# A change to a kernel

A Trainium2 kernel in raw Bass. Each change is traced through the code before it is run; then its result is given, and at the end why.

## The inputs

From the reference program:

~~~python
kernel_name = 'mk_prb_d2_jaxref_r8_f5b2c4'
~~~

The reference program's inputs, by name, type and shape:

~~~text
L0_attn_x: float32 [16, 256, 128]
L0_attn_Wq: float32 [128, 128]
L0_attn_Wk: float32 [128, 128]
L0_attn_Wv: float32 [128, 128]
L0_attn_Wo: float32 [128, 128]
L0_ffn_Wg: float32 [128, 8]
L0_ffn_bg: float32 [8]
L0_ffn_W1: float32 [8, 128, 512]
L0_ffn_b1: float32 [8, 512]
L0_ffn_W2: float32 [8, 512, 128]
L0_ffn_b2: float32 [8, 128]
L1_attn_w_qkv: float32 [128, 384]
L1_attn_w_proj: float32 [128, 128]
L1_attn_b_proj: float32 [128]
L1_ffn_W_r: float32 [128, 128]
L1_ffn_W_k: float32 [128, 128]
L1_ffn_W_v: float32 [128, 128]
L1_ffn_mu_r: float32 [128]
L1_ffn_mu_k: float32 [128]
~~~

## The kernel

This version passes the check below. Parts that the changes do not touch are left out, as marked.

~~~python
import functools
from contextlib import ExitStack
import numpy as np
import concourse.bass as bass
from concourse import mybir
P = 128
D = 128
H, DH = 16, 8
B, T = 16, 256
TOK = B * T
NT = TOK // P
GT = 4
NG = NT // GT
NE, HID, TOPK = 8, 512, 2
# ... lines 15 to 22 left out
for _name, _n in (("ident", P), ("head_mask", P + H), ("cos", 2 * DH), ("sin", 2 * DH), ("first", NE),
# ... lines 24 to 28 left out
def constant_table():
# ... lines 30 to 34 left out
    put("ident", row == col)
# ... lines 36 to 38 left out
    put("head_mask", np.concatenate([row // DH == col // DH, row // DH == np.arange(H)[None, :]], 1))
    put("iota", col + 0 * row)
    half = DH // 2
# ... lines 42 to 44 left out
    for name, a in (("cos", np.concatenate([cos, cos], 1)), ("sin", np.concatenate([sin, -sin], 1))):
        put(name, a.reshape(2, P, DH).transpose(1, 0, 2).reshape(P, -1))
# ... lines 47 to 53 left out
def build(nc, x_in, Wq, Wk, Wv, Wo, Wg, bg, W1, b1, W2, b2, w_qkv, w_proj, b_proj, W_r, W_k, W_v,
# ... lines 55 to 57 left out
    ALU, ACT, AX = mybir.AluOpType, mybir.ActivationFunctionType, mybir.AxisListType
    ds = bass.ds
    st = ExitStack()
    def sbuf(name, shape, dt=f32):
        return st.enter_context(nc.sbuf_tensor(name, shape, dt))
    def sem(name):
        return st.enter_context(nc.semaphore(name))
# ... lines 65 to 67 left out
    def const(name):
        lo, hi = CONSTS[name]
        return cst[:, lo:hi]
    def passing(name):
        lo, hi = CONSTS[name]
        return cq[:, lo - NKEPT:hi - NKEPT]
    ident = const("ident")
# ... lines 75 to 79 left out
    NQ = 3 * D + NE
    DA = D + H
    NW = 2 * D + DA
    qkv = sbuf("qkv", [P, NT * NW])
    qkv3 = qkv[:, :].rearrange("p (n c) -> p n c", c=NW)
# ... lines 85 to 90 left out
    w_in = sbuf("w_in", [P, NQ])
# ... lines 92 to 136 left out
    E9 = DH + 1
    HED = H * E9 * DH
    outer = [sbuf(f"outer{n}", [P, HED])[:, :] for n in range(2)]
    high = [sbuf(f"high{n}", [P, HED], f32r)[:, :] for n in range(3)]
    low = [sbuf(f"low{n}", [P, HED], f32r)[:, :] for n in range(3)]
    def kept(r, p):
        return 2 if r else p
# ... lines 144 to 151 stand in the diff
        return b[:, lo * NT * NE:(lo + n) * NT * NE]
    chosen = phi_all[:, 0:TOPK * (NT + 1) * NE // 2].bitcast(bf16).rearrange("p (k a e) -> p k a e", k=TOPK, e=NE)
    oh = chosen[:, :, 1:, :]
    lg, eqs = (routing(outer[1], n, 1).rearrange("p (a e) -> p a e", e=NE) for n in (2, 3))
    masked, behind = (routing(cq, n, 1).rearrange("p (a e) -> p a e", e=NE) for n in (0, 1))
    prod = routing(cq, 2, 2).rearrange("p (k a e) -> p k a e", k=TOPK, e=NE)
    NPRE = NE * (NT + 1)
# ... lines 159 to 170 left out
    BY_SCALAR = (2, 3, 4, 5)
    def valued(g):
        return sum(n in BY_SCALAR for n in range(g + 1)), sum(n not in BY_SCALAR for n in range(g + 1))
    rden = sbuf("rden", [P, 2 * H])[:, :].rearrange("p (t h) -> p t h", t=2)
    def row(n):
        return r32[:, n, :]
    late = sbuf("late", [P, 2 * D + 2 * P + 2 * H * E9])
# ... lines 178 to 183 stand in the diff
    gate_of_all = yT0[:, 0:NT * NE].rearrange("p (a e) -> p a e", e=NE)
    ps_all = st.enter_context(nc.psum_tensor("banks", [P, 8 * 512], f32))
    ps = [ps_all[:, n * 512:(n + 1) * 512] for n in range(8)]
    consts_in, passing_in, wts_in, late_in = sem("consts_in"), sem("passing_in"), sem("wts_in"), sem("late_in")
    x_loaded = [sem(f"x_loaded{g}") for g in range(NG)]
    w_late_in, w_late_ps, w_late_ready = sem("w_late_in"), sem("w_late_ps"), sem("w_late_ready")
    wT_ps, wT_ready = sem("wT_ps"), sem("wT_ready")
# ... lines 191 to 206 left out
    rope_ready, rot_ready, rot_last, exp_part, phi_parts, phi_ready = (
        sem("rope_ready"), sem("rot_ready"), sem("rot_last"), sem("exp_part"), sem("phi_parts"), sem("phi_ready"))
    xg_in = [sem(f"xg_in{n}") for n in range(NX)]
    w1_in = [sem(f"w1_in{n}") for n in range(NX)]
    w2_in = sem("w2_in")
    xgT_ps, xgT_ready, up_ps, gelu_ready = sem("xgT_ps"), sem("xgT_ready"), sem("up_ps"), sem("gelu_ready")
    down_ps, ye_ready = sem("down_ps"), sem("ye_ready")
    ye_out = [sem(f"ye_out{n}") for n in range(NX)]
    y_filled = sem("y_filled")
    high_ready, low_ready, low_third = sem("high_ready"), sem("low_ready"), sem("low_third")
    outer_ready, cum_ps, cq_ready, sums_ready, y_ready = (
# ... lines 218 to 223 stand in the diff
        return not isinstance(g, int) or g >= n
    def till(g, n):
        return not isinstance(g, int) or g <= n
    def moments(v, layer, g, n):
        for k in range(GT):
            last = nc.vector.bn_stats(stats[n][:, k, :], x_sb[:, ds(g * GT + k, 1), :])
        last.then_inc(ln_stats[layer], 1)
# ... lines 231 to 234 left out
    def deviation(pool, layer, g, n):
        pool.wait_ge(ln_mv[layer], g + 1)
        step = 3 * g - (layer == 0 and g > 0)
        nc.gpsimd.tensor_tensor(ve[n][:, :], mv[n][:, :, 1], eps4[:, :], ALU.add).then_inc(deviation_step[layer], 1)
# ... lines 239 to 243 left out
        nc.gpsimd.tensor_tensor(minus[n][:, :], mv[n][:, :, 0], rstd[n][:, :], ALU.mult).then_inc(deviation_step[layer], 1)
# ... lines 245 to 260 left out
    def normalise_first(v):
        v.wait_ge(deviation_step[0], 2)
        for k in range(GT):
            nc.vector.tensor_scalar(xn[0][:, k, :], x_sb[:, k, :], mv[0][:, k, 0:1], rstd[0][:, k:k + 1],
                                    ALU.subtract, ALU.mult).then_inc(xn_ready[0], 1)
    def keep_warm(n, bank=2):
        for _ in range(n):
            nc.tensor.matmul(ps[bank], zeros_bf[:, :], zeros_bf[:, :].unsqueeze(1).broadcast_to([P, 4, P]),
                             start=True, stop=True)
    def xT_first(pe):
        for h in range(2):
            for t in range(2):
                pe.wait_ge(xn_ready[0], 2 * h + t + 1)
                last = nc.tensor.transpose(ps[h][:, t * P:(t + 1) * P], xn[0][:, 2 * h + t, :], ident)
            last.then_inc(xT_ps, 1)
            keep_warm(1)
    def xT_tensor(pe, g, p):
        pe.wait_ge(xn_ready[0], g + GT)
        pe.wait_ge(xT_ready, max(g, 2))
        for k in range(GT):
            last = nc.tensor.transpose(ps[p][:, k * P:(k + 1) * P], xn[g % NB][:, k, :], ident)
# ... lines 282 to 286 left out
    def values1_half(pe, g, h, p):
# ... lines 288 to 290 left out
        for t in range(2):
            last = nc.tensor.matmul(ps[6 + h][:, t * NV:(t + 1) * NV], xT[p][:, 2 * h + t, :], w_in[:, 2 * D:NQ],
# ... lines 293 to 296 left out
    def queries1_tensor(pe, g, h, p):
        if g * 2 + h >= 3:
            pe.wait_ge(rope_ready, g * 2 + h - 2)
        for t in range(2):
            last = nc.tensor.matmul(qk_bank(g, h)[:, t * 2 * D:(t + 1) * 2 * D], xT[p][:, 2 * h + t, :], w_in[:, 0:2 * D],
                                    start=True, stop=True)
        last.then_inc(qk_ps, 1)
    def xT_first_scalar(act):
        for h in range(2):
            act.wait_ge(xT_ps, h + 1)
            nc.scalar.copy(xT[0][:, 2 * h:2 * h + 2, :].rearrange("p a b -> p (a b)"), ps[h][:, 0:2 * P]
                           ).then_inc(xT_ready, 1)
    def xT_scalar(act, g, p):
# ... lines 310 to 312 left out
        nc.scalar.copy(xT[p][:, :, :].rearrange("p a b -> p (a b)"), ps[p]).then_inc(xT_ready, 1)
    def values1_scalar(act, g, h):
        act.wait_ge(v_ps, g * 2 + h + 1)
        nc.scalar.copy(qkv3[:, ds(g * GT + 2 * h, 2), 2 * D:NQ],
                       ps[6 + h][:, 0:2 * NV].rearrange("p (t c) -> p t c", t=2)).then_inc(v_raw, 1)
    def by_position(name):
        return const(name).rearrange("p (t d) -> p t d", d=DH).unsqueeze(2).broadcast_to([P, 2, 2 * H, DH])
    def rope_products(v, g, h):
        v.wait_ge(qk_ps, g * 2 + h + 1)
        raw = qk_bank(g, h).rearrange("p (t h d) -> p t h d", t=2, d=DH)
        for name, a in (("cos", qkv3), ("sin", qk_exp)):
            last = nc.vector.tensor_tensor(a[:, ds(g * GT + 2 * h, 2), 0:2 * D].rearrange("p t (h d) -> p t h d", d=DH),
                                           raw, by_position(name), ALU.mult)
# ... lines 326 to 332 left out
    def place_biases(act):
        act.wait_ge(bias_rows, 16 * 18)
        nc.scalar.copy(bias[:, :], bias_raw).then_inc(bias_ready, 1)
    def rope_terms(g, f):
        half = DH // 2
        q = qkv3[:, ds(g * GT, GT), 0:2 * D].rearrange("p t (h d) -> p t h d", d=DH)
        e = qk_exp[:, ds(g * GT, GT), :].rearrange("p t (h d) -> p t h d", d=DH)
        return q[:, :, :, f * half:(f + 1) * half], e[:, :, :, (1 - f) * half:(2 - f) * half]
    def rope_sum(pool, g):
        pool.wait_ge(rope_ready, g * 2 + 2)
        for f in range(2):
            a, b = rope_terms(g, f)
            last = nc.gpsimd.tensor_tensor(a, a, b, ALU.add)
        last.then_inc(rot_ready, 1)
    BY_VECTOR = (NG - 2, NG - 1)
    def rope_sum_vector(v, g, f):
        v.wait_ge(rope_ready, g * 2 + 2)
        a, b = rope_terms(g, f)
        nc.vector.tensor_tensor(a, a, b, ALU.add).then_inc(rot_last, 1)
    def exp_relu(act, g):
        if g in BY_VECTOR:
            act.wait_ge(rot_last, 2 * BY_VECTOR.index(g) + 2)
        else:
            act.wait_ge(rot_ready, g + 1)
        nc.scalar.activation(qk_exp[:, ds(g * GT, GT), :], qkv3[:, ds(g * GT, GT), 0:2 * D], ACT.Exp).then_inc(exp_part, 1)
        if g < NG - 1:
            relu(act, g)
    def relu(act, g):
        act.wait_ge(exp_part, g + 1)
        q = qkv3[:, ds(g * GT, GT), 0:2 * D]
# ... lines 363 to 377 left out
    def turns_tensor(pe):
        pe.wait_ge(turn_key, 1)
        pe.wait_ge(v_raw, NG * 2)
        nc.tensor.matmul(ps[6][:, 0:NSP], ones_r[:, :].bitcast(f32), by_turn[:, 0, :], start=True, stop=True
# ... lines 382 to 387 left out
    READY_AT = (20, 25)
    SUMS_AT = tuple(1 + i * 33 // 16 + 2 * sum(i > n for n in READY_AT) for i in range(NT + 2))
# ... lines 390 to 398 left out
    def gather_y(pool, g, n):
        k, i = n // GT, g * GT + n % GT
        if n == 0:
            for m in range(NX):
                pool.wait_ge(ye_out[m], 16 * len(range(m, slots_till(g), NX)))
            pool.wait_ge(phi_ready, 2 * (g + 1))
# ... lines 405 to 413 left out
    def store(sp, base, s, at):
        j, n = slot(base, s), s % NX
        sp.wait_ge(ye_ready, j + 1)
        sp.dma_start(y_dram.rearrange("(s r) d -> s r d", r=P)[ds(at, 1), :, :].rearrange("a r d -> r (a d)"), ye[n][:, :]
# ... lines 418 to 425 left out
    def xg_transpose(pe, base, s):
# ... lines 427 to 430 left out
        batches = sum(at + 2 < j for at in Y_STEP)
        if batches:
            pe.wait_ge(yT_ready, batches)
        nc.tensor.transpose(ps[6][:, 0:P], xg[n][:, :], ident).then_inc(xgT_ps, 1)
    SLOT_BANKS = (4, 7, 3)
    def slot_bank(j):
        return ps[SLOT_BANKS[j % 3]]
    def up(pe, base, s):
# ... lines 439 to 443 left out
        for c in range(NC):
            last = nc.tensor.matmul(slot_bank(j)[:, c * P:(c + 1) * P], w1[n][:, c * P:(c + 1) * P], xgT[p][:, :],
                                    start=True, stop=True)
        last.then_inc(up_ps, 1)
    def down(pe, base, s, e):
        j, p = slot(base, s), s % 2
# ... lines 450 to 455 stand in the diff
                                    start=(c == 0), stop=(c == NC - 1))
        last.then_inc(down_ps, 1)
    def xgT_copy(act, base, s):
        j, p = slot(base, s), s % 2
        act.wait_ge(xgT_ps, j + 1)
        if from_(j, 2):
            act.wait_ge(up_ps, j - 1)
        nc.scalar.copy(xgT[p][:, :], ps[6][:, 0:P]).then_inc(xgT_ready, 1)
    def gelu(act, base, s, e):
        j, p = slot(base, s), s % 2
        act.wait_ge(up_ps, j + 1)
        if from_(j, 2):
            act.wait_ge(down_ps, j - 1)
        for c in range(NC):
            last = nc.scalar.activation(hidT[p][:, c, :], slot_bank(j)[:, c * P:(c + 1) * P], ACT.Gelu_apprx_tanh,
                                        bias=b1T[:, ds(e * NC + c, 1)])
        last.then_inc(gelu_ready, 1)
# ... lines 473 to 478 stand in the diff
    def some(base, s):
        return not isinstance(base, int) or 0 <= base + s < NS
    def expert_tensor(pe, base, s, expert, between=None, batch=None):
        if base + s == -1:
            up(pe, base, s + 1)
        if some(base, s + 2):
# ... lines 485 to 509 left out
    def phi(v, b, p):
        v.wait_ge(phi_parts, b // 2 + 1)
        nc.vector.scalar_tensor_tensor(out=phib[p][:, :, :], in0=qk_exp[:, ds(b * 2, 2), :], scalar=1.0,
                                       in1=qkv3[:, ds(b * 2, 2), 0:2 * D], op0=ALU.min, op1=ALU.add).then_inc(phi_ready, 1)
    def outer_of(r):
        return outer[r].rearrange("p (e h d) -> p e h d", e=E9, d=DH)
    def attn_keys(act, b, r, p):
        act.wait_ge(phi_ready, b + 1)
# ... lines 518 to 522 left out
        nc.scalar.copy(outer_of(r)[:, DH, :, :], phib[p][:, r, D:2 * D].rearrange("p (h d) -> p h d", d=DH)
                       ).then_inc(den_ready, 1)
    def attn_outer(v, b, r, p):
        k = phib[p][:, r, D:2 * D].rearrange("p (h d) -> p h d", d=DH)
        vv = qkv3[:, b * 2 + r, 2 * D:3 * D].rearrange("p (e h) -> p e h", h=H)
# ... lines 528 to 532 left out
        if r == 0:
            v.wait_ge(phi_ready, b + 1)
        nc.vector.tensor_tensor(outer_of(r)[:, 0:DH, :, :],
                                k.unsqueeze(1).broadcast_to([P, DH, H, DH]),
                                vv.unsqueeze(3).broadcast_to([P, DH, H, DH]), ALU.mult).then_inc(outer_ready, 1)
    def attn_high(act, b, r, p):
        i = b * 2 + r
# ... lines 540 to 546 stand in the diff
        n = kept(r, p)
        cols = slice(0, HED if b * 2 + r == 0 else THIRD)
        nc.vector.tensor_tensor(low[n][:, cols], outer[r][:, cols], high[n].bitcast(f32)[:, cols], ALU.subtract
                                ).then_inc(low_ready, 1)
    def attn_low_third(pool, i):
        b, r = i // 2, i % 2
        n = kept(r, b % 2)
        pool.wait_ge(high_ready, i + 1)
        if r == 1 and 1 <= b <= B - 2:
            pool.wait_ge(phi_ready, b + 2)
        pool.wait_ge(low_ready, i + 1)
        pool.wait_ge(cum_ps, i)
# ... lines 559 to 579 stand in the diff
        v.wait_ge(cum_ps, i + 1)
# ... lines 581 to 596 stand in the diff
    def attn_divide(v, b):
        v.wait_ge(rden_ready, b + 1)
        if from_(b, 1):
            v.wait_ge(yT_ps, b)
        nc.vector.scalar_tensor_tensor(out=y_tok.rearrange("p (t h e) -> p t h e", t=2, e=DH),
                                       in0=rden.unsqueeze(3).broadcast_to([P, 2, H, DH]), scalar=1.0 / EPS_DEN,
                                       in1=sums[:, :, :, 0:DH], op0=ALU.min, op1=ALU.mult).then_inc(y_ready, 1)
    def attn_transpose(pe, b):
# ... lines 605 to 607 left out
        if b % 2 == 0:
            nc.tensor.transpose(ps[6][:, 3 * P:4 * P], gate_row[:, b * NGR:(b + 2) * NGR], ident)
        for t in range(2):
            last = nc.tensor.transpose(ps[6][:, P + t * P:P + (t + 1) * P], y_tok[:, t * P:(t + 1) * P], ident)
        last.then_inc(yT_ps, 1)
    def attn_yT(act, b):
# ... lines 614 to 616 left out
        if b % 2 == 0:
            nc.scalar.copy(gT[:, :], ps[6][:, 3 * P:4 * P])
        nc.scalar.copy(yT0, ps[6][:, P:3 * P]).then_inc(yT_ready, 1)
    def attn_tokens_bank(pe):
        nc.tensor.matmul(ps[5][:, 0:2 * D], zeros_bf[:, :], zeros_bf[:, :].unsqueeze(1).broadcast_to([P, 2, P]),
                         start=True, stop=False, skip_group_check=True).then_inc(tokens_bank, 1)
    def attn_tokens(act, b):
# ... lines 624 to 627 left out
        nc.scalar.copy(ps[5][:, 0:2 * D].rearrange("p (t c) -> p t c", t=2), x_sb[:, 2 * b:2 * b + 2, :]
                       ).then_inc(tokens_put, 1)
    def attn_project(pe, b):
# ... lines 631 to 637 left out
        cols = slice(b % 2 * 2 * D, (b % 2 + 1) * 2 * D)
        nc.tensor.matmul(ps[5][:, 0:2 * D], gT[:, :], bias[:, cols], start=False, stop=True,
                         skip_group_check=True).then_inc(o_ps, 1)
    def attn_x(act, b):
        act.wait_ge(o_ps, b + 1)
        nc.scalar.copy(x_sb[:, 2 * b:2 * b + 2, :], ps[5][:, 0:2 * D].rearrange("p (t c) -> p t c", t=2)
                       ).then_inc(x_attn, 1)
    Y_STEP = [SUMS_AT[2 * b + 2] + 1 for b in range(B)]
    def steps(eng, expert_step, even, odd, first=None, second=None, third=None, last=None):
        for j in range(-2, SUMS_AT[-1] + 2):
            if first and j == SUMS_AT[0] - 2:
                first()
            between = None
            if j == SUMS_AT[0] - 2:
                between = second
            elif j == SUMS_AT[0] - 1:
                between = third
            elif j in SUMS_AT:
                between = functools.partial(even, SUMS_AT.index(j))
            elif j - 1 in SUMS_AT:
                between = functools.partial(odd, SUMS_AT.index(j - 1))
            elif last and j == SUMS_AT[NT] - 1:
                between = last
            expert_step(eng, 0, j, between=between, batch=Y_STEP.index(j) if j in Y_STEP else None)
    at = [0]
    def view(n):
        at[0] += n
        return qkv[:, at[0] - n:at[0]]
# ... lines 666 to 671 left out
    v_aug = view(GT * DA).rearrange("p (n c) -> p n c", c=DA)
    kvm = view(2 * DA).rearrange("p (b c) -> p b c", c=DA)
    rcp = view(GT * H).rearrange("p (n h) -> p n h", h=H)
# ... lines 675 to 679 left out
    assert at[0] <= NT * NW
    kv_bank = ps_all[:, 2 * 512:4 * 512].rearrange("p (n c) -> p n c", c=2 * D)
    nd_bank = ps_all[:, 6 * 512:8 * 512].rearrange("p (n c) -> p n c", c=256)
    y_in = [sem(f"y_in{g}") for g in range(NG)]
    x1_part, x1_tile = sem("x1_part"), sem("x1_tile")
    xT2_ps, xT2_ready, mu_x, mixed = sem("xT2_ps"), sem("xT2_ready"), sem("mu_x"), sem("mixed")
    q_ps, kv_ps, r_ps, kf_ps = sem("q_ps"), sem("kv_ps"), sem("r_ps"), sem("kf_ps")
# ... lines 687 to 693 stand in the diff
    out_done = [sem("out_done0"), sem("out_done1")]
    y1_half, yT1_half_ps, yT1_half, pr_half, res_half = (
        sem("y1_half"), sem("yT1_half_ps"), sem("yT1_half"), sem("pr_half"), sem("res_half"))
    pads, rest_last = sem("pads"), sem("rest_last")
    def x1_of(g):
        return x_sb[:, ds(g * GT, GT), :].rearrange("p a c -> p (a c)")
    def combine(v, g, lo=0, hi=GT):
        def part(n, k):
            i = g * GT + n
            return nc.vector.scalar_tensor_tensor(out=x_sb[:, i, :], in0=y_moe[:, i, k, :], scalar=sel[k][:, i:i + 1],
                                                  in1=x_sb[:, i, :], op0=ALU.mult, op1=ALU.add)
# ... lines 705 to 715 left out
    def xT2_transpose(pe, g):
# ... lines 717 to 719 left out
        else:
            pe.wait_ge(cq_ready, NT)
        if from_(g, 3):
            pe.wait_ge(yT1_ready, g - 2)
        for n in range(GT):
            last = nc.tensor.transpose(ps[1][:, n * P:(n + 1) * P], xn[g % NB][:, n, :], ident)
# ... lines 726 to 728 left out
    def xT2_copy(act, g, p):
# ... lines 730 to 733 left out
        nc.scalar.copy(xT2_of(p)[:, :, 1:T + 1], ps[1].rearrange("p (b t) -> p b t", t=T)).then_inc(xT2_ready, 1)
# ... lines 735 to 742 left out
    def mix(v, g, p):
        v.wait_ge(mu_x, g + 1)
        for m in range(2):
            t = mix_t[p][m].rearrange("p (b t) -> p b t", t=T)
            last = nc.vector.scalar_tensor_tensor(out=t, in0=xT2_of(p)[:, :, 0:T], scalar=one_mu[:, m:m + 1],
                                                  in1=t, op0=ALU.mult, op1=ALU.add)
        last.then_inc(mixed, 1)
# ... lines 750 to 756 stand in the diff
        v.wait_ge(qparts, g + 1)
        if from_(g, 1):
            v.wait_ge(nd_ps, g)
        nc.vector.scalar_tensor_tensor(out=phi_q, in0=e_q, scalar=1.0, in1=r_q, op0=ALU.min, op1=ALU.add
                                       ).then_inc(phiq_ready, 1)
    def square_keys(v, g):
        v.wait_ge(relu_ready, g + 1)
        if from_(g, 1):
# ... lines 765 to 771 stand in the diff
                                const("head_mask").unsqueeze(1).broadcast_to([P, 2, DA]), ALU.mult
                                ).then_inc(KV_ready, 1)
    def divide(v, g):
        v.wait_ge(nd_ps, g + 1)
        nc.vector.reciprocal(rcp, nd_bank[:, :, D:DA]).then_inc(rcp_ready, 1)
        v.wait_ge(rcp_ready, g + 1)
        if from_(g, 1):
            v.wait_ge(yT1_ps, g)
        nc.vector.tensor_tensor(y1.rearrange("p (n h d) -> p n h d", h=H, d=DH),
                                nd_bank[:, :, 0:D].rearrange("p n (h d) -> p n h d", d=DH),
                                rcp.unsqueeze(3).broadcast_to([P, GT, H, DH]), ALU.mult).then_inc(y1_ready, 1)
    def ffn(v, g, p):
# ... lines 784 to 787 left out
        nc.vector.scalar_tensor_tensor(out=res[p], in0=tanh_r, scalar=1.0, in1=ps[5], op0=ALU.add, op1=ALU.mult
                                       ).then_inc(ffn_ready, 1)
    def add_x1(pool, g, p):
        pool.wait_ge(ffn_ready, g + 1)
        nc.gpsimd.tensor_tensor(res[p], res[p], x1_of(g), ALU.add).then_inc(rest_ready, 1)
    def finish(v, g, p):
        v.wait_ge(rest_ready, g + 1)
        v.wait_ge(pr_ps, g + 1)
        nc.vector.tensor_tensor(res[p], ps[4], res[p], ALU.add).then_inc(res_ready, 1)
    def k_scalar(act, g):
# ... lines 798 to 804 stand in the diff
    def q_scalar(act, g):
        act.wait_ge(q_ps, g + 1)
        if from_(g, 1):
            act.wait_ge(phiq_ready, g)
        nc.scalar.activation(e_q, ps[7], ACT.Exp)
        nc.scalar.activation(r_q, ps[7], ACT.Relu).then_inc(qparts, 1)
    def yT1_copy(act, g):
# ... lines 812 to 814 left out
        nc.scalar.copy(yT1, ps[1]).then_inc(yT1_ready, 1)
# ... lines 816 to 824 left out
        nc.scalar.activation(tanh_r, ps[4], ACT.Tanh, scale=0.5).then_inc(tanh_ready, 1)
    def kv_tensor(pe, g, p):
# ... lines 827 to 829 left out
        else:
            pe.wait_ge(ye_ready, NS - 2)
            pe.wait_ge(cq_ready, NT)
# ... lines 833 to 836 left out
    def q_tensor(pe, g, p):
        if from_(g, 1):
            pe.wait_ge(y1_ready, g)
# ... lines 840 to 843 left out
    def y1_transpose(pe, g):
        pe.wait_ge(y1_ready, g + 1)
        pe.wait_ge(xT2_ready, min(g + 3, NG) if isinstance(g, int) else g + 3)
        for n in range(GT):
            last = nc.tensor.transpose(ps[1][:, n * P:(n + 1) * P], y1[:, n * P:(n + 1) * P], ident)
# ... lines 849 to 861 left out
    def keys_tensor(pe, g, p):
        if from_(g, 1):
            pe.wait_ge(ffn_ready, g)
        else:
            pe.wait_ge(x_attn, B)
        nc.tensor.matmul(ps[5], wT[:, 2, :], mix_t[p][1], start=True, stop=True).then_inc(kf_ps, 1)
    def project2_tensor(pe, g):
        pe.wait_ge(yT1_ready, g + 1)
        pe.wait_ge(tanh_ready, min(g + 2, NG) if isinstance(g, int) else g + 2)
        nc.tensor.matmul(ps[4], ones_r[:, :], bias[:, BIASP:NBIAS].unsqueeze(1).broadcast_to([P, GT, D]),
                         start=True, stop=False, skip_group_check=True)
        for n in range(GT):
            last = nc.tensor.matmul(ps[4][:, n * P:(n + 1) * P], yT1[:, n * P:(n + 1) * P], wproj[:, :],
                                    start=False, stop=(n == GT - 1), skip_group_check=True)
        last.then_inc(pr_ps, 1)
    def KV_tensor(pe, g):
# ... lines 878 to 884 stand in the diff
                last = nc.tensor.matmul(ps[0][:, b * 256:b * 256 + DA], phi_k[:, n * D:(n + 1) * D],
                                        v_aug[:, n, :], start=(r == 0), stop=(r == 1))
        last.then_inc(KV_ps, 1)
    def values_tensor(pe, g):
        pe.wait_ge(kact_ready, g + 1)
        for n in range(GT):
            last = nc.tensor.matmul(ps[5][:, n * P:(n + 1) * P], k_act[:, n * P:(n + 1) * P], wT[:, 3, :],
# ... lines 892 to 898 stand in the diff
        for n in range(GT):
            last = nc.tensor.matmul(nd_bank[:, n, 0:DA], phi_q[:, n * P:(n + 1) * P], kvm[:, n // 2, :],
                                    start=True, stop=True)
        last.then_inc(nd_ps, 1)
    AHEAD2 = 3
    def group_tensor(pe, g, p):
# ... lines 905 to 908 left out
        if g and till(g, NG - 2):
# ... lines 910 to 922 left out
    def last_tensor(pe):
# ... lines 924 to 933 left out
        for h in range(2):
            pe.wait_ge(y1_half, h + 1)
            for n in range(h * HALF, (h + 1) * HALF):
                last = nc.tensor.transpose(ps[2 * h + 1][:, n * P:(n + 1) * P], y1[:, n * P:(n + 1) * P], ident)
            last.then_inc(yT1_half_ps, 1)
        project2_tensor(pe, g - 1)
        for h in range(2):
            nc.tensor.matmul(out_half(h), ones_r[:, :], bias[:, BIASP:NBIAS].unsqueeze(1).broadcast_to([P, HALF, D]),
# ... lines 942 to 949 left out
    def last_scalar(act):
# ... lines 951 to 957 left out
        for h in range(2):
            act.wait_ge(yT1_half_ps, h + 1)
            nc.scalar.copy(yT1_last[:, h * HALF * P:(h + 1) * HALF * P], ps[2 * h + 1][:, h * HALF * P:(h + 1) * HALF * P]
                           ).then_inc(yT1_half, 1)
    def last_vector(v):
# ... lines 963 to 967 left out
        v.wait_ge(nd_ps, g + 1)
        nc.vector.reciprocal(rcp, nd_bank[:, :, D:DA]).then_inc(rcp_ready, 1)
        v.wait_ge(rcp_ready, g + 1)
        v.wait_ge(yT1_ps, g)
        for h in range(2):
            tiles = slice(h * HALF, (h + 1) * HALF)
            nc.vector.tensor_tensor(y1[:, h * HALF * P:(h + 1) * HALF * P].rearrange("p (n h d) -> p n h d", h=H, d=DH),
                                    nd_bank[:, tiles, 0:D].rearrange("p n (h d) -> p n h d", d=DH),
                                    rcp[:, tiles, :].unsqueeze(3).broadcast_to([P, HALF, H, DH]), ALU.mult
# ... lines 977 to 979 left out
        nc.vector.tensor_tensor(res[p], res[p], x1_of(g), ALU.add).then_inc(rest_last, 1)
        finish(v, g - 1, 1 - p)
        v.wait_ge(rest_last, 1)
        for h in range(2):
            half = res[p][:, h * HALF * P:(h + 1) * HALF * P]
            v.wait_ge(pr_half, h + 1)
            nc.vector.tensor_tensor(half, out_half(h), half, ALU.add).then_inc(res_half, 1)
    def group_vector(v, g, p):
# ... lines 988 to 996 left out
        if till(g, NG - 2):
# ... lines 998 to 1004 left out
    def group_scalar(act, g, p):
# ... lines 1006 to 1008 left out
        if till(g, NG - 2):
# ... lines 1010 to 1013 left out
        if till(g, NG - 2):
            mu_scalar(act, g + 1, 1 - p)
        if till(g, NG - 3):
            normalise(act, 1, g + 2)
    def group_pool(pool, g, p):
        if till(g, NG - 2):
# ... lines 1020 to 1038 left out
    with nc.Block() as block:
        @block.sync
        def _(sp):
# ... lines 1042 to 1051 left out
            sp.dma_start(cq[:, 0:NCONST - NKEPT], consts[:, NKEPT:]).then_inc(passing_in, 16)
            for g in range(5, NG):
                load_x(g)
            for n, w in enumerate((Wo, W_r, W_k, W_v)):
                sp.dma_start(w_raw[:, 3 + n, :], w).then_inc(w_late_in, 16)
            sp.dma_start(w_raw[0:NE * NC, 7, :], b1.rearrange("e (c p) -> (e c) p", p=P)).then_inc(w_late_in, 16)
            sp.dma_start(bg_sb[:, :], bg.rearrange("(a e) -> a e", a=1).broadcast_to([P, NE])).then_inc(bias_in, 16)
# ... lines 1059 to 1067 left out
            def spread_biases(lo, hi):
                for n in range(lo, hi):
                    for q in range(4):
                        at = (4 * n + q) * NE
                        sp.dma_start(bias_raw[at:at + NE, n * D:(n + 1) * D].rearrange("e (p c) -> e p c", c=NE),
# ... lines 1073 to 1080 left out
            for g in range(2, NG):
# ... lines 1082 to 1087 left out
                if g == 6:
                    spread_biases(2, 4)
                    for n in range(2):
                        at = 2 * NE * n
                        sp.dma_start(bias_raw[at:at + 1, BIASP:NBIAS].rearrange("a (p c) -> a p c", c=1),
# ... lines 1093 to 1128 left out
        def _(act):
            act.dma_start(cst[:, :], consts[:, 0:NKEPT]).then_inc(consts_in, 16)
            for n, w in enumerate((Wq, Wk, Wv)):
                act.dma_start(w_raw[:, n, :], w).then_inc(wts_in, 16)
            act.dma_start(w_in[:, 3 * D:NQ], Wg).then_inc(wts_in, 16)
            act.wait_ge(wT_ps, 1)
            nc.scalar.copy(w_in[:, 0:2 * D], ps[4][:, 0:2 * P])
            nc.scalar.copy(w_in[:, 2 * D:3 * D].rearrange("p (e h) -> p h e", h=H),
                           ps[4][:, 2 * P:3 * P].rearrange("p (h e) -> p h e", e=DH)).then_inc(wT_ready, 1)
            xT_first_scalar(act)
            normalise(act, 0, 1)
            for g in range(NG):
                for h in range(2):
                    values1_scalar(act, g, h)
                if g == 1:
                    act.wait_ge(passing_in, 16)
                    nc.scalar.copy(ones_bf[:, :], passing("ones"))
                    nc.scalar.copy(tri_bf[:, :], passing("tri_excl"))
                if g == 2:
                    nc.scalar.copy(tri_r[:, :], passing("tri_incl"))
                    nc.scalar.copy(ones_r[:, :], passing("ones"))
                if g == 3:
                    nc.scalar.copy(token[:, :, :].rearrange("p g n -> p (g n)"), passing("token"))
                    nc.scalar.copy(row_mat[:, :], const("row_no").broadcast_to([P, P]))
                if g == 4:
                    nc.scalar.copy(row_no2[:, :, :], passing("iota").unsqueeze(2).broadcast_to([P, P, 2])
# ... lines 1155 to 1161 left out
            nc.scalar.copy(wT[:, 0:3, :].rearrange("p a b -> p (a b)"), ps[0][:, 0:3 * P])
            nc.scalar.activation(wT[:, 3, :], ps[0][:, 3 * P:4 * P], ACT.Copy, scale=0.5)
            nc.scalar.copy(b1T[:, :], ps[1][:, 0:NE * NC]).then_inc(w_late_ready, 1)
# ... lines 1165 to 1168 left out
            nc.scalar.copy(slot_no2[:, :, :], ps[7][:, 0:NSP].unsqueeze(2).broadcast_to([P, NSP, 2])
                           ).then_inc(slot_no_ready, 1)
            for g in BY_SCALAR:
# ... lines 1172 to 1175 left out
                for k in range(GT):
                    at = slice(k // 2, N8 // 2, GT // 2)
                    last = nc.scalar.activation(hot_val[g % NHOT][:, at, 0:n, k % 2], hot_hi[g % NHOT][:, at, 0:n, k % 2],
                                                ACT.Copy, scale=const("token_by_tile")[:, g * GT + k:g * GT + k + 1])
# ... lines 1180 to 1186 left out
            def even(i):
# ... lines 1188 to 1196 left out
            def odd(i):
# ... lines 1198 to 1216 left out
            def third():
                attn_high(act, 0, 1, 0)
            steps(act, lambda act, base, s, between=None, batch=None: expert_scalar(act, base, s, expert, between, batch),
                  even, odd,
                  first=first, second=second, third=third, last=last)
# ... lines 1222 to 1224 left out
        def _(pool):
# ... lines 1226 to 1243 left out
            for j in range(NS):
                if j + AHEAD < NS:
                    gather(pool, j + AHEAD)
                if j in SUMS_AT[0:NT - 1]:
                    attn_low_third(pool, SUMS_AT.index(j) + 1)
                for q, at in enumerate(Y_AT):
                    if j == at:
                        gathers_y(pool, q, 1)
                for g in range(2):
                    if j == SUMS_AT[READY_AT[g]] + 7:
# ... lines 1254 to 1257 left out
        def _(pe):
# ... lines 1259 to 1262 left out
            for n in range(3):
                last = nc.tensor.transpose(ps[4][:, n * P:(n + 1) * P], w_raw[:, n, :], ident)
# ... lines 1265 to 1281 left out
            for n in range(4):
                nc.tensor.transpose(ps[0][:, n * P:(n + 1) * P], w_raw[:, 3 + n, :], ident)
            nc.tensor.transpose(ps[1][:, 0:NE * NC], w_raw[0:NE * NC, 7, :], ident[0:NE * NC, 0:NE * NC]
# ... lines 1285 to 1305 left out
            pe.wait_ge(late_in, 16 * 2)
            pe.wait_ge(idx_ready, 2)
            expert = expert_of(pe)
            def even(i):
                if i >= 3 and i % 2:
                    attn_project(pe, i // 2 - 1)
                if i == NT:
# ... lines 1313 to 1325 stand in the diff
        def _(v):
            TT, TS, RED = nc.vector.tensor_tensor, nc.vector.tensor_scalar, nc.vector.tensor_reduce
            nc.vector.memset(zeros_bf[:, :], 0.0).then_inc(zeros_ready, 1)
            nc.vector.memset(bias_raw, 0.0).then_inc(zeros_ready, 1)
            nc.vector.memset(keep, 1.0).then_inc(route, 1)
            v.wait_ge(route, 1)
            nc.vector.memset(keep.rearrange("p (e a) -> p e a", e=NE)[:, :, 0:1], 0.0).then_inc(route, 1)
# ... lines 1333 to 1343 left out
            def choose():
                def per_tile(a):
                    return a.unsqueeze(2).broadcast_to([P, NT, NE])
                def per_expert(a):
                    return a.unsqueeze(1).broadcast_to([P, NT, NE])
                v.wait_ge(v_raw, NT // 2)
                v.wait_ge(bias_in, 16 * 5)
                TT(lg, qkv3[:, :, 3 * D:NQ], per_expert(bg_sb[:, :]), ALU.add).then_inc(logits_read, 1)
                v.wait_ge(logits_read, 1)
                cur, less = lg, behind
                for k in range(TOPK):
                    best, at = row(k), row(2)
                    done(RED(best, cur, AX.X, ALU.max))
                    done(TT(less, cur, per_tile(best), ALU.subtract))
                    done(nc.vector.scalar_tensor_tensor(out=eqs, in0=less, scalar=0.0,
                                                        in1=per_expert(const("first")), op0=ALU.is_equal, op1=ALU.mult))
                    done(RED(at, eqs, AX.X, ALU.max))
                    TT(oh[:, k, :, :], per_expert(const("first")), per_tile(at), ALU.is_equal).then_inc(rank_in, 1)
                    if k == 0:
                        v.wait_ge(rank_in, 1)
                        done(nc.vector.scalar_tensor_tensor(out=masked, in0=oh[:, 0, :, :], scalar=-BIG,
                                                            in1=behind, op0=ALU.mult, op1=ALU.add))
# ... lines 1366 to 1379 left out
            TS(one_mu[:, :], mu[:, :], -1.0, 1.0, ALU.mult, ALU.add)
# ... lines 1381 to 1383 left out
            done(nc.vector.tensor_tensor_scan(pre, keep, counts, 0.0, ALU.mult, ALU.add))
            by_expert = pre.rearrange("p (e a) -> p e a", e=NE)
            done(TS(e8i[:, 0, :], by_expert[:, :, NT], float(P - 1), None, ALU.add))
            done(TS(e8i[:, 1, :], e8i[:, 0, :], 7, None, ALU.logical_shift_right))
            ends = e8[:, 0, :]
            done(nc.vector.tensor_tensor_scan(ends, e8[:, 1, :], e8i[:, 1, :], 0.0, ALU.mult, ALU.add))
            done(TT(e8[:, 1, :], ends, e8i[:, 1, :], ALU.subtract))
            nc.vector.scalar_tensor_tensor(out=places, in0=e8[:, 1, :].unsqueeze(1).broadcast_to([P, NT + 1, NE]),
                                           scalar=float(P), in1=by_expert.rearrange("p e a -> p a e"),
                                           op0=ALU.mult, op1=ALU.add).then_inc(places_ready, 1)
            v.wait_ge(places_ready, 1)
            v.wait_ge(rank_ps, 1)
            done(TT(place_of_all, tile_ranks, places[:, 0:NT, :], ALU.add))
            done(TT(prod, place_of_all.unsqueeze(1).broadcast_to([P, TOPK, NT, NE]), oh, ALU.mult))
            with nc.allow_low_precision(reason="whole numbers below 2 ** 14"):
                done(RED(ranki[:, 0, :, :], prod, AX.X, ALU.add))
# ... lines 1400 to 1404 left out
            done(TT(e8[:, 2, :], const("row_no").broadcast_to([P, NE]), ends, ALU.is_ge))
            TS(opened[:, :, :], places[:, GT:NT + 1:GT, :], const("rows_in_front"), None, ALU.is_le)
            done(RED(slot_col[:, :], e8[:, 2, :], AX.X, ALU.add))
            RED(turn[:, 1:2], opened[:, :, :], AX.XY, ALU.add)
# ... lines 1409 to 1411 left out
            done(nc.vector.scalar_tensor_tensor(out=turn[:, 2:3], in0=turn[:, 0:1], scalar=-float(NG * P),
                                                in1=const("row_no"), op0=ALU.mult, op1=ALU.add))
            done(nc.vector.scalar_tensor_tensor(out=turn[:, 3:4], in0=turn[:, 1:2], scalar=float(P), in1=turn[:, 2:3],
                                                op0=ALU.mult, op1=ALU.add))
            TS(by_turn[:, 0, :], ident[:, 0:NSP], turn[:, 3:4], None, ALU.mult).then_inc(turn_key, 1)
# ... lines 1417 to 1422 left out
            def hot(o, numbers, n, at):
                return TT(o, numbers[:, 0:n, :].unsqueeze(1).broadcast_to([P, N8 // 2, n, 2]), pairs(at, n), ALU.is_equal)
            def pairs(a, n):
                return a.rearrange("p (j t) -> p j t", t=2).unsqueeze(2).broadcast_to([P, N8 // 2, n, 2])
# ... lines 1427 to 1440 left out
            done(RED(turn[:, 4:5], by_turn[:, 1, :], AX.X, ALU.add))
# ... lines 1442 to 1450 left out
            for g in range(NG):
                if g not in BY_SCALAR:
# ... lines 1453 to 1456 left out
                    TT(hot_val[g % NHOT][:, :, 0:n, :], hot_hi[g % NHOT][:, :, 0:n, :], pairs(token[:, g, :], n), ALU.mult
# ... lines 1458 to 1466 left out
            TS(slot_tok[:, :], ps[2][:, 0:NS], float(TOK // 2), None, ALU.add).then_inc(idx_ready, 1)
# ... lines 1468 to 1473 left out
            both = TT(oh[:, 0, :, :], oh[:, 0, :, :], oh[:, 1, :, :], ALU.add)
# ... lines 1475 to 1477 left out
            RED(row(5), masked, AX.X, ALU.add)
            v.wait_ge(route, n_route[0])
            v.wait_ge(bias_ready, 1)
            done(TT(gate_of_all, masked, oh[:, 0, :, :], ALU.mult))
            def gates():
                done(nc.vector.reciprocal(row(8), row(5)))
                done(TT(row(7), row(6), row(8), ALU.mult))
                done(nc.vector.scalar_tensor_tensor(out=row(9), in0=row(8), scalar=EPS_GATE, in1=row(7), op0=ALU.add, op1=ALU.add))
                done(nc.vector.reciprocal(row(3), row(9)))
                TT(sel[0][:, :], row(8), row(3), ALU.mult)
                done(TT(sel[1][:, :], row(7), row(3), ALU.mult))
                done(TT(gate_of_all, gate_of_all, sel[0][:, :].unsqueeze(2).broadcast_to([P, NT, NE]), ALU.mult))
            def split_gates():
                whole = gate_of_all.unsqueeze(2).broadcast_to([P, NT, 2, NE])
                done(nc.vector.tensor_copy(gate_parts[:, :, :, 0, :], whole))
                TT(gate_parts[:, :, :, 1, :], whole, gate_parts[:, :, :, 0, :].bitcast(f32), ALU.subtract
                   ).then_inc(gates_split, 1)
            def tile(b, r, p):
                i = b * 2 + r
                attn_apply(v, b, r, p)
# ... lines 1498 to 1503 stand in the diff
                if till(b, B - 2):
                    attn_low(v, b + 1, r, 1 - p)
                if r == 1 and till(b, B - 3):
                    phi(v, b + 2, p)
            for b in range(2):
                phi(v, b, b)
            for r in range(2):
                attn_outer(v, 0, r, 0)
            gates()
# ... lines 1513 to 1518 stand in the diff
                    if 2 * b + r in READY_AT:
                        g = READY_AT.index(2 * b + r)
                        combine(v, g)
                        x1_moments(v, g)
                if b == B - 2:
                    for p in range(2):
                        nc.vector.memset(xT2_of(p)[:, :, 0:1], 0.0).then_inc(pads, 1)
                    nc.vector.memset(v_aug[:, :, D:DA], 1.0).then_inc(pads, 1)
# ... lines 1527 to 1535 left out
def kernel(**inputs):
# ... lines 1537 to 1546 left out
    out = nc.dram_tensor("out_0", (B, T, D), mybir.dt.float32, kind="ExternalOutput").ap()
# ... lines 1548 to 1550 left out
~~~

## The check

Each version is built for the chip and then run in the instruction-level simulator with its race detector on. The run must end, and the outputs must be finite and agree with the reference within bounds. A version can fail by a data race, a semaphore race, a deadlock, NaN or inf, wrong values, a read of memory that it has not written, or a refusal by the build. The simulator fills memory that was never written with NaN and refuses most reads of bytes that still belong to an earlier tile. The race detector takes semaphore waits and drains, with what follows from them, as order. Queue order serves between TensorE's matmuls and transposes, except in the row-tile case below; on another engine it does not order a compute instruction's write after an earlier compute instruction's read, whatever the distance. It also counts as data races, when nothing orders them, two engines on one PSUM bank and 32-partition quadrant, reads included; two matmuls from different row tiles of one tiling mode into one bank and quadrant; and two Pool instructions in which different Q7 cores both read or both write the same 16 partitions, the cores being counted from each operand's start partition. A wait on an engine's compute instruction covers its earlier compute instructions. Most reads of SBUF or PSUM bytes last written under another tensor's name are refused, padding included.

## Change 1, to the kernel above

~~~diff
--- before.py
+++ after.py
@@ -144,8 +144,9 @@
     w_raw = outer[0][:, 0:8 * P].rearrange("p (n c) -> p n c", c=P)
     tri_r = sbuf("tri_r", [P, P], f32r)
     ones_r = sbuf("ones_r", [P, P], f32r)
-    cq = sbuf("cq", [P, HED])[:, :]
-    cq4 = cq.rearrange("p (e h d) -> p e h d", e=E9, d=DH)
+    DK = DH + 1
+    cq = sbuf("cq", [P, E9 * H * DK])[:, :]
+    cq4 = cq.rearrange("p (e h d) -> p e h d", e=E9, d=DK)
     phi_all = sbuf("phi", [P, 2 * 2 * 2 * D])
     phib = [phi_all[:, p * 4 * D:(p + 1) * 4 * D].rearrange("p (t c) -> p t c", t=2) for p in range(2)]
     def routing(b, lo, n):
@@ -178,6 +179,8 @@
     y_tok, yT0 = late[:, 0:2 * D], late[:, 2 * D:2 * D + 2 * P]
     sums = late[:, 2 * D + 2 * P:].rearrange("p (t h e) -> p t h e", t=2, e=E9)
     gT = sbuf("gT", [P, P], f32r)
+    KV0 = w_in[:, 0:DA]
+    qT = w_in[:, DA:DA + P]
     bias_raw = late[:, 0:NBIAS]
     gate_row = xn_all[:, 2:4, :, :].rearrange("p n c f -> p (n c f)")
     gate_parts = gate_row.bitcast(f32r).rearrange("p (a c s e) -> p a c s e", a=NT, c=2, s=2)
@@ -218,6 +221,7 @@
         sem("outer_ready"), sem("cum_ps"), sem("cq_ready"), sem("sums_ready"), sem("y_ready"))
     rden_ready, yT_ps, yT_ready, o_ps, x_attn = (
         sem("rden_ready"), sem("yT_ps"), sem("yT_ready"), sem("o_ps"), sem("x_attn"))
+    KV_ps, KV_ready, qT_ready, rest_put = sem("KV_ps"), sem("KV_ready"), sem("qT_ready"), sem("rest_put")
     tokens_put, tokens_bank, den_ready = sem("tokens_put"), sem("tokens_bank"), sem("den_ready")
     ITS = NG // 2
     def from_(g, n):
@@ -450,6 +454,7 @@
         pe.wait_ge(gelu_ready, j + 1)
         if not from_(j, 1):
             pe.wait_ge(w2_in, 16 * NE)
+        attn_beside(pe, j, slot_bank(j))
         y = slot_bank(j)[:, 0:D]
         for c in range(NC):
             last = nc.tensor.matmul(y, hidT[p][:, c, :], w2_sb[:, ds(e * NC + c, 1), :],
@@ -473,6 +478,7 @@
     def out_copy(act, base, s):
         j, n = slot(base, s), s % NX
         act.wait_ge(down_ps, j + 1)
+        attn_beside_scalar(act, j, slot_bank(j))
         if from_(j, NX):
             act.wait_ge(ye_out[n], (base // NX + s // NX) * 16)
         nc.scalar.copy(ye[n][:, :], slot_bank(j)[:, 0:D]).then_inc(ye_ready, 1)
@@ -540,7 +546,7 @@
         act.wait_ge(outer_ready, i + 1)
         act.wait_ge(den_ready, i + 1)
         if from_(b, 2 - r):
-            act.wait_ge(cum_ps, b * 2 - (0 if r else 2))
+            act.wait_ge(cum_ps, b * 2 - (0 if r else 3))
         nc.scalar.copy(high[kept(r, p)], outer[r]).then_inc(high_ready, 1)
     def attn_low(v, b, r, p):
         v.wait_ge(high_ready, b * 2 + r + 1)
@@ -559,21 +565,56 @@
         nc.gpsimd.tensor_tensor(low[n][:, THIRD:HED], outer[r][:, THIRD:HED], high[n].bitcast(f32)[:, THIRD:HED],
                                 ALU.subtract).then_inc(low_third, 1)
     NBANK, EB = 3, E9 // 3
+    NEXT = 512 + H
+    first_sums = ps_all[:, EB * D:EB * D + DA]
     THIRD = 2 * EB * D
+    def attn_KV(pe, b):
+        pe.wait_ge(phi_ready, b + 1)
+        k = phib[b % 2][:, 0, D:2 * D]
+        nc.tensor.matmul(first_sums[:, 0:D], k, qkv3[:, 2 * b, 2 * D:3 * D], start=True, stop=True)
+        nc.tensor.matmul(first_sums[:, D:DA], k, ones_r[:, 0:H].bitcast(f32), start=True, stop=True).then_inc(KV_ps, 1)
+    def attn_mask_KV(v, b):
+        v.wait_ge(KV_ps, b + 1)
+        nc.vector.tensor_tensor(KV0.rearrange("p (e h) -> p e h", h=H), first_sums.rearrange("p (e h) -> p e h", h=H),
+                                const("head_mask")[:, P:P + H].unsqueeze(1).broadcast_to([P, E9, H]), ALU.mult
+                                ).then_inc(KV_ready, 1)
+    QT_AT = [0] + [SUMS_AT[2 * b - 1] for b in range(1, B)]
+    REST_AT = [SUMS_AT[0] + 1] + [SUMS_AT[2 * b] for b in range(1, B)]
+    def attn_beside(pe, j, bank):
+        if j in QT_AT:
+            b = QT_AT.index(j)
+            pe.wait_ge(phi_ready, b + 1)
+            nc.tensor.transpose(bank[:, D:2 * D], phib[b % 2][:, 1, 0:D], ident)
+        if j in REST_AT:
+            b = REST_AT.index(j)
+            pe.wait_ge(KV_ready, b + 1)
+            pe.wait_ge(qT_ready, b + 1)
+            nc.tensor.matmul(bank[:, D:D + DA], qT, KV0, start=True, stop=True)
+    def attn_beside_scalar(act, j, bank):
+        if j in QT_AT:
+            nc.scalar.copy(qT, bank[:, D:2 * D]).then_inc(qT_ready, 1)
+        if j in REST_AT:
+            b = REST_AT.index(j)
+            if b >= 1:
+                act.wait_ge(sums_ready, 2 * b)
+            nc.scalar.copy(cq4[:, :, :, DH], bank[:, D:D + DA].rearrange("p (e h) -> p e h", h=H)).then_inc(rest_put, 1)
     def attn_cumsum(pe, b, r, p):
         i = b * 2 + r
         if from_(i, 1):
             pe.wait_ge(cq_ready, i)
         pe.wait_ge(low_ready, i + 1)
-        parts = [(tri_r, kept(r, p))] + ([(ones_r, kept(0, p))] if r else [])
+        at = kept(r, p)
+        if r == 0 and b >= 1:
+            pe.wait_ge(KV_ready, b + 1)
+        if r == 1 and till(b, B - 2):
+            attn_KV(pe, b + 1)
         for n in range(NBANK):
             cols = slice(n * EB * D, (n + 1) * EB * D)
-            o = ps[n][:, 0:EB * D]
+            o = ps_all[:, n * NEXT:n * NEXT + EB * D]
             if n == NBANK - 1 and i >= 1:
                 pe.wait_ge(low_third, i)
-            for m, (w, at) in enumerate(parts):
-                nc.tensor.matmul(o, w[:, :], high[at][:, cols], start=(m == 0), stop=False)
-                last = nc.tensor.matmul(o, w[:, :], low[at][:, cols], start=False, stop=(m == len(parts) - 1))
+            nc.tensor.matmul(o, tri_r[:, :], high[at][:, cols], start=True, stop=False)
+            last = nc.tensor.matmul(o, tri_r[:, :], low[at][:, cols], start=False, stop=True)
         last.then_inc(cum_ps, 1)
     def attn_apply(v, b, r, p):
         i = b * 2 + r
@@ -581,16 +622,19 @@
         if from_(i, 1):
             v.wait_ge(sums_ready, i)
         q = phib[p][:, r, 0:D]
-        cum = ps_all[:, 0:NBANK * 512].rearrange("p (n c) -> p n c", n=NBANK)[:, :, 0:EB * D]
-        nc.vector.tensor_tensor(cq.rearrange("p (n e c) -> p n e c", n=NBANK, c=D),
-                                cum.rearrange("p n (e c) -> p n e c", c=D),
-                                q.unsqueeze(1).unsqueeze(1).broadcast_to([P, NBANK, EB, D]), ALU.mult
-                                ).then_inc(cq_ready, 1)
+        cum = ps_all[:, 0:NBANK * NEXT].rearrange("p (n c) -> p n c", n=NBANK)[:, :, 0:EB * D]
+        nc.vector.tensor_tensor(cq.rearrange("p (n e h d) -> p n e h d", n=NBANK, h=H, d=DK)[:, :, :, :, 0:DH],
+                                cum.rearrange("p n (e h d) -> p n e h d", h=H, d=DH),
+                                q.rearrange("p (h d) -> p h d", d=DH).unsqueeze(1).unsqueeze(1)
+                                .broadcast_to([P, NBANK, EB, H, DH]), ALU.mult).then_inc(cq_ready, 1)
     def attn_sums(v, i, r):
         v.wait_ge(cq_ready, i + 1)
         if i >= 2 and r == 0:
             v.wait_ge(y_ready, i // 2)
-        nc.vector.tensor_reduce(sums[:, r, :, :].rearrange("p h e -> p e h"), cq4, AX.X, ALU.add).then_inc(sums_ready, 1)
+        if r == 1:
+            v.wait_ge(rest_put, i // 2 + 1)
+        nc.vector.tensor_reduce(sums[:, r, :, :].rearrange("p h e -> p e h"), cq4[:, :, :, 0:DK if r else DH], AX.X, ALU.add
+                                ).then_inc(sums_ready, 1)
     def attn_reciprocal(v, b):
         v.wait_ge(sums_ready, 2 * b + 2)
         nc.vector.reciprocal(rden, sums[:, :, :, DH]).then_inc(rden_ready, 1)
@@ -687,7 +731,7 @@
     qparts, kparts, v_ready = sem("qparts"), sem("kparts"), sem("v_ready")
     phiq_ready, phik_ready, kact_ready = sem("phiq_ready"), sem("phik_ready"), sem("kact_ready")
     relu_ready = sem("relu_ready")
-    KV_ps, KV_ready, nd_ps, rcp_ready, y1_ready = sem("KV_ps"), sem("KV_ready"), sem("nd_ps"), sem("rcp_ready"), sem("y1_ready")
+    nd_ps, rcp_ready, y1_ready = sem("nd_ps"), sem("rcp_ready"), sem("y1_ready")
     yT1_ps, yT1_ready = sem("yT1_ps"), sem("yT1_ready")
     tanh_ready, vf_ps, pr_ps = sem("tanh_ready"), sem("vf_ps"), sem("pr_ps")
     ffn_ready, rest_ready, res_ready = sem("ffn_ready"), sem("rest_ready"), sem("res_ready")
@@ -750,7 +794,7 @@
     def phi_k_vector(v, g):
         v.wait_ge(kparts, g + 1)
         if from_(g, 1):
-            v.wait_ge(KV_ps, g)
+            v.wait_ge(KV_ps, B + g)
         nc.vector.scalar_tensor_tensor(out=phi_k, in0=e_k, scalar=1.0, in1=r_k, op0=ALU.min, op1=ALU.add
                                        ).then_inc(phik_ready, 1)
     def phi_q_vector(v, g):
@@ -765,7 +809,7 @@
             v.wait_ge(vf_ps, g)
         nc.vector.tensor_tensor(k_act, k_relu, k_relu, ALU.mult).then_inc(kact_ready, 1)
     def mask_KV(v, g):
-        v.wait_ge(KV_ps, g + 1)
+        v.wait_ge(KV_ps, B + g + 1)
         if from_(g, 1):
             v.wait_ge(nd_ps, g)
         nc.vector.tensor_tensor(kvm, ps[0].rearrange("p (b c) -> p b c", b=2)[:, :, 0:DA],
@@ -798,7 +842,7 @@
         act.wait_ge(kv_ps, g + 1)
         if from_(g, 1):
             act.wait_ge(phik_ready, g)
-            act.wait_ge(KV_ps, g)
+            act.wait_ge(KV_ps, B + g)
         nc.scalar.activation(e_k.rearrange("p (n c) -> p n c", c=D), kv_bank[:, :, 0:D], ACT.Exp)
         nc.scalar.activation(r_k.rearrange("p (n c) -> p n c", c=D), kv_bank[:, :, 0:D], ACT.Relu).then_inc(kparts, 1)
         nc.scalar.copy(v_aug[:, :, 0:D], kv_bank[:, :, D:2 * D]).then_inc(v_ready, 1)
@@ -878,7 +922,7 @@
         pe.wait_ge(phik_ready, g + 1)
         pe.wait_ge(v_ready, g + 1)
         if from_(g, 1):
-            pe.wait_ge(KV_ready, g)
+            pe.wait_ge(KV_ready, B + g)
         for b in range(2):
             for r in range(2):
                 n = 2 * b + r
@@ -892,7 +936,7 @@
                                     start=True, stop=True)
         last.then_inc(vf_ps, 1)
     def nd_tensor(pe, g):
-        pe.wait_ge(KV_ready, g + 1)
+        pe.wait_ge(KV_ready, B + g + 1)
         pe.wait_ge(phiq_ready, g + 1)
         if from_(g, 1):
             pe.wait_ge(y1_ready, g)
@@ -1313,13 +1357,15 @@
                     kv_tensor(pe, 0, 0)
                 if i < NT:
                     attn_cumsum(pe, i // 2, i % 2, i // 2 % 2)
+            def third():
+                attn_KV(pe, 0)
             def odd(i):
                 if i == NT:
                     xT2_transpose(pe, 1)
             def last():
                 xT2_transpose(pe, 0)
             steps(pe, lambda pe, base, s, between=None, batch=None: expert_tensor(pe, base, s, expert, between, batch),
-                  even, odd, last=last)
+                  even, odd, third=third, last=last)
             groups(pe, group_tensor)
             last_tensor(pe)
         @block.vector
@@ -1498,6 +1544,8 @@
                 if till(b, B - 2):
                     attn_outer(v, b + 1, r, 1 - p)
                 attn_sums(v, i, r)
+                if r == 1 and till(b, B - 2):
+                    attn_mask_KV(v, b + 1)
                 if r == 1:
                     attn_reciprocal(v, b)
                     attn_divide(v, b)
@@ -1513,6 +1561,7 @@
             attn_low(v, 0, 0, 0)
             split_gates()
             attn_low(v, 0, 1, 0)
+            attn_mask_KV(v, 0)
             for b in range(B):
                 for r in range(2):
                     tile(b, r, b % 2)
~~~

### Trace

**Step 1. The hunks.**
- `cq` grows from `HED` = 9·16·8 = 1152 to 9·16·9 = 1296 columns; `cq4` gets a ninth `d` column.
- `KV0` and `qT` are new names for `w_in[:, 0:144]` and `w_in[:, 144:272]`.
- New semaphores: `KV_ps`, `KV_ready` (moved up), `qT_ready`, `rest_put`.
- `down` gains `attn_beside`; `out_copy` gains `attn_beside_scalar`; both use the slot bank.
- `attn_high` waits for `b*2 - 3` where r = 0.
- `attn_KV`, `attn_mask_KV`, `QT_AT`, `REST_AT` are added. `attn_cumsum` drops the `ones_r` part and places outputs at `n * NEXT`, `NEXT` = 528.
- `attn_apply` and `attn_sums` follow the new `cq` layout.
- The later phase's `KV_ps` and `KV_ready` counts are shifted by `B`.
- PE gets `third`, calling `attn_KV(pe, 0)`; the Vector stream gets `attn_mask_KV` calls.

**Step 2. Where do the PSUM outputs land?** `o` starts at 0, 528, 1056 with 384 columns: 0–383 (bank 0), 528–911 (bank 1), 1056–1439 (bank 2). None crosses a bank. `first_sums` is 384:528. Its first matmul fills 384–511, all bank 0; its second fills 512–527, all bank 1. Bytes are disjoint from the cumulative outputs, but banks 0 and 1 are shared with them, in all four quadrants.

**Step 3. Do the `start=True` flags damage a group?** The Trainium skill's PSUM page says such a matmul clears written-bits, not data, over the whole bank. `attn_KV(b + 1)` runs before the loop in `attn_cumsum`, and each loop group opens and closes in turn. In `down`, the beside matmul precedes the `c == 0` start. No open group is cut.

**Step 4. Is the mathematics kept?** The values are laid out `(e h)`; `KV0` is `[h d, e h]`, masked by `row // DH == h`; its last 16 columns are key sums. `qT` comes from tile 1 of the batch. The product adds tile 0's whole contribution to tile 1, through `cq4[:, :, :, DH]`. The r = 0 reduction takes 0:8, r = 1 takes 0:9. This replaces the removed `ones_r` term.

**Step 5. `KV0` and `qT` lifetimes.** `mask_KV(b+1)` follows `attn_sums` for r = 1, which waits `rest_put` ≥ b + 1, hence after the PE read of `KV0`. The next `qT` copy sits behind `down_ps` for a later slot: b = 0 reads it at j = 2, and the next write is at `SUMS_AT[1]` = 3. The `w_in` weights were last used by projections earlier on PE, covered by `KV_ps` and `down_ps`. These hold.

**Step 6. The ninth `cq` column.** For b ≥ 1 ACT waits `sums_ready` ≥ 2b, after tile 2b − 1 read it. For b = 0 it waits `down_ps` ≥ 3, whose PE instruction follows a wait on `KV_ready` ≥ 1, so Vector's earlier routing use of `cq` is done. It is written before the first 0:9 read by `rest_put` ≥ 1.

**Step 7. `attn_high` count.** On PE, `high[p]` at r = 0 was last read by tile 2(b−2), now only by that tile's cumsum. Its completion is `cum_ps` = 2b − 3. For b = 2, the wait is 1. The value fits the removal of the second reader.

**Step 8. Is every bank-0 write by PE ordered with the Vector read of `first_sums`? A middle trip.** b = 1: `attn_KV(1)` is issued in cumsum tile 1. `mask_KV(1)` runs in Vector's tile (0, 1), after apply waited `cum_ps` ≥ 2. The next PE write to banks 0 and 1 is cumsum tile 2, guarded by `if r == 0 and b >= 1: pe.wait_ge(KV_ready, b + 1)`, here 2. Ordered both ways. At the last batch, b = 15, the wait is 16, and no `attn_KV(16)` follows.

**Step 9. The first trip.** `SUMS_AT[0]` = 1. PE's `third` runs at j = 0: `attn_KV(pe, 0)`, `KV_ps` = 1. At j = 1 `even(0)` runs `attn_cumsum(pe, 0, 0, 0)`. Its printed waits: `from_(0, 1)` is false; `low_ready` ≥ 1; the `KV_ready` guard is skipped because b = 0; `low_third` is skipped because i = 0. Then it writes 0–383 and 528–911.
Vector's order is `attn_low(v, 0, 0, 0)` (`low_ready` = 1), `split_gates()`, `attn_low(v, 0, 1, 0)` (`low_ready` = 2), then `attn_mask_KV(v, 0)`, reading 384–527. The PE wait for 1 covers only the first of these. `mask_KV(0)` waits `KV_ps` ≥ 1, which orders it after `attn_KV(0)` but not against the cumsum.

**Step 10. Does another wait close it?** PE's first wait on `KV_ready` ≥ 1 is `attn_beside` at `REST_AT[0]` = 2, in the `down` of slot 2, after the cumsum at j = 1. Through ACT: its `rest_put` work is also at slot 2. Vector's next signals after the mask come from tile 0, and `attn_apply` waits `cum_ps` ≥ 1, thus after the cumsum. Earlier `phi_ready`, `outer_ready` and `low_ready` counts precede the mask. Pool's `attn_low_third` signals are not waited for at i = 0. Lines 485 to 509 of `expert_tensor` are left out, but every Vector signal printed between mask and cumsum is accounted for, and none reaches PE. The cumsum writes and the mask read stay unordered on banks 0 and 1; the PSUM page calls that a collision even at disjoint columns.

**Step 11. Remaining places.** The shifted `B + g` counts match sixteen `attn_KV` and sixteen mask increments. Deadlock: rest(b) needs mask(b), which needs cumsum 2b − 1, issued at an earlier slot; the chain moves forward. `attn_apply` now has four free dimensions on paper, but the output folds to 144 by 8 and the PSUM input to two; whether the builder folds them is not shown. `cq` adds 576 bytes per partition; the total cannot be formed.

**Step 12. Forecast.** The first certain fault expected is the bank conflict at tile 0: cumsum matmuls against `attn_mask_KV(v, 0)`, left open by `b >= 1`. A build refusal over the four-dimensional operands is a lesser possibility. The race detector is expected to report the unordered PSUM access.

Verdict before the run: it fails with a data race (chance of passing: 9 in 100).

### Result

The version failed with a data race.

~~~text
PsumBankConflict: PSUM bank conflict (core 0): DVE READ(banks) and the earlier PE WRITE(banks) both use PSUM bank 0, partitions 0-31, and nothing orders them: the earlier instruction is PE instruction #297 and engine DVE is only synchronized with PE instructions through #285.
Prior Instruction I-6350 :  PE Matmult out=[dt.float32@banks_set:[[4096, 128], [1, 384]]] in=[dt.float32r@low0_set:[[1152, 128], [1, 384]], dt.float32r@tri_r_set:[[128, 128], [1, 128]]] start_tensor_calc=False stop_tensor_calc=True tile_size=(128, 128) tile_position=(0, 0) 
Current Instruction I-11203 : DVE TensorTensor wait:S[KV_ps]>=1 out=[dt.float32@w_in_set:[[392, 128], [1, 144]]] in=[dt.float32@banks_set+384:[[4096, 128], [1, 144]], dt.float32@cst_set+256:[[346, 128], [0, 9], [1, 16]]] op=AluOpType.mult  update:S[KV_ready]++1
~~~

## Trying a fix

Step 9 found this: PE #297 is the first matmul of `attn_cumsum(pe, 0, 0, 0)`, writing 384 columns of bank 0; the DVE reader at +384 is `attn_mask_KV(v, 0)`, synchronized only through #285. The guard needs to cover b = 0, making the cumsum wait for `KV_ready` ≥ 1.

~~~diff
--- before.py
+++ after.py
@@ -605,5 +605,5 @@
         pe.wait_ge(low_ready, i + 1)
         at = kept(r, p)
-        if r == 0 and b >= 1:
+        if r == 0:
             pe.wait_ge(KV_ready, b + 1)
         if r == 1 and till(b, B - 2):
~~~

Every r = 0 cumsum now waits for its own batch's mask, so the first read of `first_sums` precedes the next PE writes to banks 0 and 1. The new risk is a deadlock: mask 0 needs `low_ready` 2 and ACT's `third` at j = 0, one step before the cumsum, so likely none. Later faults in `attn_beside` or in the new `cq` layout may still have been hidden. Chance of passing: 77 in 100.

The patched version passed the check.

The pass confirms that one wait at b = 0 orders the mask's read before tile 0's cumsum, without the feared deadlock; it was not run on a chip. It cures the fault, giving up that cumsum's overlap with `split_gates`, the second `attn_low` and the mask. The try's "first matmul" is false: `low0` with `start_tensor_calc=False` names the second. `attn_mask_KV(v, 0)` before the first `attn_low` is another place, not run.

## Why change 1 failed

The deciding rule is from the Trainium skill's PSUM page: two engines on one bank and quadrant collide even at disjoint columns. It measured an error status and wrong reads, so a chip run is harmed when the accesses overlap (not run). Before the change, `attn_apply` was the attention's Vector reader of these banks: each later cumsum waited `cq_ready` of i, and tile 0 had no earlier such read to wait for.

The trace in hindsight. The forecast was right. Step 9 decided it, by finding tile 0's cumsum unordered against the mask; step 10 ruled out other printed signals. Step 10 had to pass over the left-out part of `expert_tensor`; the message's "nothing orders them" agrees with it. Step 11's doubt about the operands of `attn_apply` is settled: the failing version was built and simulated, and the patched version keeps those operands and passes. Its unformed space total is settled likewise.

To carry over. When a change makes two engines share a PSUM bank and quadrant, even at different columns, trace the first trip separately: where a guard such as `b >= 1` skips the wait there, some other wait or drain has to order the two accesses.
